# A change to a kernel

A Trainium2 kernel in raw Bass. Each change is traced through the code before it is run; then its result is given, and at the end why.

## The inputs

From the reference program:

~~~python
kernel_name = 'mk_adaln_ffn_d2_seqx_r4_35e4f6'
~~~

The reference program's inputs, by name, type and shape:

~~~text
x: float32 [8, 256, 1024]
itok_B_1_14: int32 [8]
itok_B_1_7: int32 [8]
L0_cond_weight: float32 [16, 1024, 1024]
L0_ffn_gamma: float32 [1024]
L0_ffn_beta: float32 [1024]
L0_ffn_w1: float32 [1024, 1024]
L0_ffn_b1: float32 [1024]
L0_ffn_w3: float32 [1024, 1024]
L0_ffn_b3: float32 [1024]
L1_cond_weight: float32 [1024, 1024]
L1_cond_bias: float32 [1024]
L1_cond_lora_a_weights: float32 [8, 16, 1024]
L1_cond_lora_b_weights: float32 [8, 1024, 16]
L1_cond_scaling_factors: float32 [8]
L1_ffn_W_res: float32 [16, 1024]
L1_ffn_W_pre: float32 [4, 1024]
L1_ffn_W_post: float32 [4, 1024]
L1_ffn_H_res_base: float32 [4, 4]
L1_ffn_H_pre_base: float32 [4]
L1_ffn_H_post_base: float32 [4]
L1_ffn_gate: float32 [1]
L1_ffn_W_branch: float32 [256, 256]
~~~

## The kernel

This version passes the check below. Parts that the changes do not touch are left out, as marked.

~~~python
from contextlib import ExitStack
import concourse.bass as bass
from concourse import mybir
F32 = mybir.dt.float32
F32R = mybir.dt.float32r
BF16 = mybir.dt.bfloat16
I32 = mybir.dt.int32
ALU = mybir.AluOpType
ACT = mybir.ActivationFunctionType
AX = mybir.AxisListType
P = 128
LN_EPS = 1e-5
RMS_EPS = 1.1920929e-07
QMAX = 127.0
Q_FLOOR = 1e-8
ROUND = 1.5 * 2.0 ** 23
INV_TAU = 10.0
SINKHORN = 50
def adaln_ffn(nc, x_tok, x_tr, cond_w, ids_cond, ids_lora, gamma, beta, w1, b1, w3, b3, base_w, base_w_nat,
              lora_a, lora_bt, lora_b_nat, bias_row, bias_col, scaling, head_w, head_base, gate, branch_w, out):
    NB, _, NTOK, D = x_tok.shape
    KC = D // P
    PAIRS = KC // 2
    S = NTOK * P
    NT = NB * NTOK
    H2 = D // 2
    NA, RANK = lora_bt.shape[0], lora_bt.shape[1]
    NS = 4
    C = D // NS
    NH = head_w.shape[2]
    NR = NS * NS
    LO, LZ = 2 * 32, 3 * 32
    VC = 32
    GROUP = NT // 2
    HG = GROUP // 2
    MIX = 4
    x1_dram = nc.dram_tensor("x1_scratch", (NT, P, D), F32).ap()
    r_dram = nc.dram_tensor("r_scratch", (NT, P, D), F32).ap()
    y_dram = nc.dram_tensor("y_scratch", (NT, P, D), F32).ap()
    sw_dram = nc.dram_tensor("wscale_scratch", (2, KC, P), F32).ap()
    c_dram = nc.dram_tensor("lorahead_scratch", (NA, RANK, NH), F32).ap()
    cb_dram = nc.dram_tensor("biashead_scratch", (1, NH), F32).ap()
    def wait(eng, sem, n):
        if isinstance(n, int) and n <= 0:
            return
        eng.wait_ge(sem, n)
    with ExitStack() as ctx:
        def sb_in(c, name, shape, dt):
            return c.enter_context(nc.sbuf_tensor(name, shape, dt))
        def sb(name, shape, dt):
            return sb_in(ctx, name, shape, dt)
        def sem(name):
            return ctx.enter_context(nc.semaphore(name))
        PS = ctx.enter_context(nc.psum_tensor("PS", [P, 8, H2], F32))
        T_BANK, O_BANK, LL_BANK, LG_BANK = 4, 6, 6, 7
        w_hi = [sb(f"w_hi{i}", [P, 2, D], F32R) for i in range(PAIRS)]
        w_lo = [sb(f"w_lo{i}", [P, 2, D], F32R) for i in range(PAIRS)]
        w_raw = [sb(f"w_raw{i}", [P, 2, D], F32) for i in range(2)]
        ident = sb("ident", [P, P], F32)
        av_hi = sb("av_hi", [P, KC, P], F32R)
# ... lines 61 to 67 left out
        def sa(name, shape, dt):
            return sb_in(part_a, name, shape, dt)
        x_raw = [sa(f"x_raw{i}", [P, 2, S], F32) for i in range(2)]
        x_hi = [sa(f"x_hi{i}", [P, 2, S], F32R) for i in range(PAIRS)]
        x_lo = [sa(f"x_lo{i}", [P, 2, S], F32R) for i in range(PAIRS)]
        w1q = sa("w1q", [P, KC, D], BF16)
        w3q = sa("w3q", [P, KC, D], BF16)
# ... lines 75 to 88 left out
        ST = len(stage)
# ... lines 90 to 123 left out
        hz = sb("hz", [P, NTOK, NH], F32)
        my = [w_raw[i // 2][:, i % 2, :] for i in range(MIX)]
        mr = [sb(f"mr{i}", [P, D], F32) for i in range(MIX)]
        md = [sb(f"md{i}", [P, D], F32) for i in range(2)]
# ... lines 128 to 136 left out
        wld = [sem(f"wld{i}") for i in range(2)]
        whi_done, wlo_done, l0_pair, l0_evac = sem("whi_done"), sem("wlo_done"), sem("l0_pair"), sem("l0_evac")
        ln_step, ln_sqrt, q1_done, q2_done = sem("ln_step"), sem("ln_sqrt"), sem("q1_done"), sem("q2_done")
        t1_done, e1_done, m1_done, o1_done = sem("t1_done"), sem("e1_done"), sem("m1_done"), sem("o1_done")
# ... lines 141 to 162 left out
        B_LOADS = 7
        NW = 2 * KC
        NST = 3 * KC
        LN_OPS = 13
        G_OPS = 3
        HD_OPS = 14
        K_OPS = 6
        SK_OPS = 12
        B_ITERS = 12
        @block.sync
        def _(sp):
            sp.dma_start(ids[0:1, 0, :], ids_cond).then_inc(ids_ld, 16)
            sp.dma_start(ids[0:1, 1, :], ids_lora).then_inc(ids_ld, 16)
            sp.wait_ge(ids_ld, 32)
            def load_w(s, pr, dyn=True):
                n = s * PAIRS + pr
                if dyn:
                    a = sp.value_load(ids[0:1, 0, bass.ds(s, 1)], min_val=0, max_val=cond_w.shape[0] - 1)
                wait(sp, wlo_done, n - 1)
                if dyn:
                    src = cond_w[bass.ds(a, 1), :, 2 * pr:2 * pr + 2, :].rearrange("a p c n -> (a p) c n")
                    sp.dma_start(w_raw[pr % 2][:, :, :], src).then_inc(wld[pr % 2], 16)
                    xs = x_tr[bass.ds(s, 1), :, 2 * pr:2 * pr + 2, :].rearrange("a p c n -> (a p) c n")
                    sp.dma_start(x_raw[pr % 2][:, :, :], xs).then_inc(wld[pr % 2], 16)
                else:
                    sp.dma_start(w_raw[pr % 2][:, :, :], base_w[:, 2 * pr:2 * pr + 2, :]).then_inc(wld[pr % 2], 16)
            def load_stage(m):
                if m >= ST and m - ST < NW:
                    sp.wait_ge(st_T, 2 * (m - ST + 1))
                elif m >= ST:
                    sp.wait_ge(v_mm, m - ST + 1 - NW)
                src = (w1, w3, base_w_nat)[m // KC]
                sp.dma_start(stage[m % ST], src[m % KC]).then_inc(st_ld[m % ST], 16)
            def load_xres(s):
                wait(sp, x1_done, NTOK * s)
                sp.dma_start(xres[:, :, :], x_tok[bass.ds(s, 1), :, :, :].rearrange("a p t n -> (a p) t n")).then_inc(xr_ld, 16)
            def store_x1(s, t):
                sp.wait_ge(x1_done, NTOK * s + t + 1)
                sp.dma_start(x1_dram[bass.ds(NTOK * s + t, 1), :, :].rearrange("a p n -> (a p) n"),
                             x1buf[t][:, :]).then_inc(x1_st[t], 16)
            for n in range(2 * PAIRS):
                load_w(n // PAIRS, n % PAIRS)
                load_stage(2 * n)
                load_stage(2 * n + 1)
            for m in range(4 * PAIRS, NST):
                load_stage(m)
            sp.wait_ge(st_inv, NW)
            with nc.allow_non_contiguous_dma(reason="2048 scales, once"):
                sp.dma_start(sw_dram.rearrange("w c p -> p (w c)"), wsc[:, 1, :]).then_inc(swst, 16)
            sp.wait_ge(swst, 16)
# ... lines 213 to 222 left out
            sp.wait_ge(c_st, 32)
            def step_a(s, stream=True, store=True):
                if stream:
                    load_w(s + 1, 0)
                    load_w(s + 1, 1)
                if store:
                    store_x1(s - 2, 0)
                if stream:
                    load_w(s + 1, 2)
                if store:
                    store_x1(s - 2, 1)
                if stream:
                    load_w(s + 1, 3)
                if store:
                    load_xres(s - 1)
            load_w(2, 2)
            load_w(2, 3)
            with sp.Fori(2, NB - 1) as s:
                step_a(s)
            for pr in range(PAIRS):
                load_w(NB, pr, dyn=False)
            step_a(NB - 1, stream=False)
            step_a(NB, stream=False)
            store_x1(NB - 1, 0)
            store_x1(NB - 1, 1)
            def load_x1n(b, t):
                sp.wait_ge(x1_st[t], 16 * NB)
                wait(sp, xt_done, 4 * (b - 1) + 2 * t + 2)
                sp.dma_start(x1n[t][:, :], x1_dram[bass.ds(NTOK * b + t, 1), :, :].rearrange("a p n -> (a p) n")
                             ).then_inc(x1n_ld[t], 16)
            def load_lora(b):
                a = sp.value_load(ids[0:1, 1, bass.ds(b, 1)], min_val=0, max_val=NA - 1)
                wait(sp, a_lo, b)
                sp.dma_start(a_st[:, :, :], lora_a[bass.ds(a, 1), :, :, :].rearrange("a p c r -> (a p) c r")).then_inc(a_ld, 16)
                wait(sp, e_lo, b)
                for r in (0, 32, 64):
                    sp.dma_start(estage[r:r + RANK, 0:D], lora_bt[bass.ds(a, 1), :, :].rearrange("a r n -> (a r) n")).then_inc(e_ld, 16)
                    sp.dma_start(estage[r:r + RANK, D:D + NH], c_dram[bass.ds(a, 1), :, :].rearrange("a r n -> (a r) n")).then_inc(e_ld, 16)
                    sp.dma_start(e_scale[r:r + RANK, :], scaling[bass.ds(a, 1), :].to_broadcast([RANK, 1])).then_inc(e_ld, 16)
            def load_xr(b):
                for t in range(NTOK):
                    wait(sp, r_st[t], 16 * b)
                    sp.dma_start(xr[t][:, :], x1_dram[bass.ds(NTOK * b + t, 1), :, :].rearrange("a p n -> (a p) n")
                                 ).then_inc(xrb_ld, 16)
            def store_y(b):
                for t in range(NTOK):
                    sp.wait_ge(xp_step, 8 * b + 7 + t)
                    sp.dma_start(y_dram[bass.ds(NTOK * b + t, 1), :, :].rearrange("a p n -> (a p) n"), y[t][:, :]
                                 ).then_inc(y_st[t], 16)
            def store_r(b):
                for t in range(NTOK):
                    sp.wait_ge(rr_done, NTOK * b + t + 1)
                    sp.dma_start(r_dram[bass.ds(NTOK * b + t, 1), :, :].rearrange("a p n -> (a p) n"), xr[t][:, :]
                                 ).then_inc(r_st[t], 16)
            def step_b(b, first=False, last=False):
                if not first:
                    store_y(b - 1)
                if not last:
                    for t in range(NTOK):
                        load_x1n(b + 1, t)
                    load_lora(b + 1)
                if not first:
                    store_r(b - 1)
                load_xr(b)
            for t in range(NTOK):
                load_x1n(0, t)
            sp.wait_ge(b_set, 1)
            for r in (RANK, 32 + RANK, 64 + RANK):
                sp.dma_start(estage[r:r + 1, 0:D], bias_row).then_inc(b_ld, 16)
                sp.dma_start(estage[r:r + 1, D:D + NH], cb_dram).then_inc(b_ld, 16)
            sp.dma_start(wbst[:, :, :], branch_w).then_inc(b_ld, 16)
            load_lora(0)
            step_b(0, first=True)
            with sp.Fori(1, NB - 1) as b:
                step_b(b)
            step_b(NB - 1, last=True)
            def load_mix(j, i):
                sp.dma_start(my[i], y_dram[bass.ds(j, 1), :, :].rearrange("a p n -> (a p) n")).then_inc(my_ld[i], 16)
                sp.dma_start(mr[i][:, :], r_dram[bass.ds(j, 1), :, :].rearrange("a p n -> (a p) n")).then_inc(my_ld[i], 16)
            for t in range(NTOK):
                sp.wait_ge(y_st[t], 16 * (NB - 1))
                sp.wait_ge(r_st[t], 16 * (NB - 1))
            sp.wait_ge(wlo_done, PAIRS * (NB + 1))
            for i in range(MIX - 1):
                load_mix(i, i)
            store_y(NB - 1)
            store_r(NB - 1)
            for t in range(NTOK):
                sp.wait_ge(y_st[t], 16 * NB)
                sp.wait_ge(r_st[t], 16 * NB)
            def store_mix(j, i):
                sp.wait_ge(mx_step, j + 1)
                sp.dma_start(out[bass.ds(j, 1), :, :].rearrange("a p n -> (a p) n"), mr[i][:, :]).then_inc(o_st[i], 16)
            def turns(jp, first=False, last=False):
                for i in range(MIX):
                    store_mix(jp * MIX + i, i)
                    if last and i >= 1:
                        continue
                    if not (first and i == 0):
                        sp.wait_ge(o_st[i - 1], 16 * jp if i == 0 else (jp + 1) * 16)
                    load_mix(jp * MIX + (i + MIX - 1), (i - 1) % MIX)
            turns(0, first=True)
            with sp.Fori(1, NT // MIX - 1) as jp:
                turns(jp)
            turns(NT // MIX - 1, last=True)
            for i in range(MIX):
                sp.wait_ge(o_st[i], NT // MIX * 16)
        @block.gpsimd
        def _(pool):
            nc.gpsimd.memset(ident[:, :], 0.0).then_inc(id_zero, 1)
            pool.wait_ge(id_zero, 1)
            nc.gpsimd.affine_select(out=ident[:, :], in_=ident[:, :], compare_op=ALU.not_equal, fill=1.0,
                                    base=0, pattern=[[-1, P]], channel_multiplier=1).then_inc(id_set, 1)
            def split_lo(s, pr, x=True):
                n = s * PAIRS + pr
                pool.wait_ge(whi_done, n + 1)
                if x:
                    nc.gpsimd.tensor_tensor(x_lo[pr][:, :, :], x_raw[pr % 2][:, :, :], x_hi[pr][:, :, :], ALU.subtract)
                nc.gpsimd.tensor_tensor(w_lo[pr][:, :, :], w_raw[pr % 2][:, :, :], w_hi[pr][:, :, :],
                                        ALU.subtract).then_inc(wlo_done, 1)
            def add_b3(s):
                pool.wait_ge(xr_ld, 16 * (s + 1))
                for t in range(NTOK):
                    nc.gpsimd.tensor_tensor(xres[:, t, :], xres[:, t, :], vecs[:, V_B3, :], ALU.add).then_inc(xb3_done, 1)
            def stream(s, x=True, b3=True):
                split_lo(s, 0, x)
                split_lo(s, 1, x)
                if b3:
                    add_b3(s - 2)
                split_lo(s, 2, x)
                split_lo(s, 3, x)
            stream(0, b3=False)
            stream(1, b3=False)
            pool.wait_ge(vec_ld, 16 * 4)
            with pool.Fori(2, NB) as s:
                stream(s)
            stream(NB, x=False)
            add_b3(NB - 1)
            def lora_lo(b):
                pool.wait_ge(a_hi, b + 1)
                nc.gpsimd.tensor_tensor(av_lo[:, :, 0:RANK], a_st[:, :, :], av_hi[:, :, 0:RANK],
                                        ALU.subtract).then_inc(a_lo, 1)
            with pool.Fori(0, NB) as b:
                lora_lo(b)
            def mix_add(j, i):
                for r in range(NS):
                    pool.wait_ge(mp_done, j * NS + (r + 1))
                    if r:
                        pool.wait_ge(ma_done, j * (NS - 1) + r)
                    nc.gpsimd.tensor_tensor(mr[i][:, :], mr[i][:, :], md[r % 2][:, :],
                                            ALU.add).then_inc(ma_done if r < NS - 1 else mx_step, 1)
            def mix_add_last(jj, i):
                pool.wait_ge(mp_done, jj + (NS * GROUP + 1))
                nc.gpsimd.tensor_tensor(mr[i][:, :], mr[i][:, :], md[i % 2][:, :], ALU.add).then_inc(ma_done, 1)
            with pool.Fori(0, GROUP // MIX) as jp:
                for i in range(MIX):
                    mix_add(jp * MIX + i, i)
            with pool.Fori(0, GROUP // MIX) as jp:
                for i in range(MIX):
                    mix_add_last(jp * MIX + i, i)
        @block.scalar
        def _(act):
            def split_hi(s, pr, x=True, later=0):
                n = s * PAIRS + pr
                act.wait_ge(wld[pr % 2], 32 * (2 * s + pr // 2 + 1) - 16 * later)
                wait(act, l0_pair, n - PAIRS + 1)
                if x:
                    nc.scalar.activation(x_hi[pr][:, :, :], x_raw[pr % 2][:, :, :], ACT.Copy)
                nc.scalar.activation(w_hi[pr][:, :, :], w_raw[pr % 2][:, :, :], ACT.Copy).then_inc(whi_done, 1)
            def evac_stage(m):
                wq = (w1q, w3q)[m // KC]
                for h in range(2):
                    act.wait_ge(st_T, 2 * m + h + 1)
                    nc.scalar.activation(wq[:, 4 * h:4 * h + 4, (m % KC) * P:(m % KC + 1) * P],
                                         PS[:, T_BANK + h, :].rearrange("p (c n) -> p c n", c=4),
                                         ACT.Identity, bias=round_c[:, 1:2]).then_inc(st_ev, 1)
            act.wait_ge(ones_set, 1)
            for pr in range(PAIRS):
                split_hi(0, pr)
                if pr < 2:
                    evac_stage(2 * pr)
                    evac_stage(2 * pr + 1)
                if pr == 2:
                    for v, src in ((V_GAMMA, gamma), (V_BETA, beta), (V_B1, b1), (V_B3, b3)):
                        act.dma_start(vecs[:, v, :], src.to_broadcast([P, D])).then_inc(vec_ld, 16)
                    act.dma_start(w24[:, :, :], head_w).then_inc(misc_ld, 16)
                    act.dma_start(bcol[:, :], bias_col).then_inc(misc_ld, 16)
                    act.dma_start(hbase[:, :], head_base.to_broadcast([P, NH])).then_inc(misc_ld, 16)
                    act.dma_start(gate_c[:, 0:1], gate.to_broadcast([P, 1])).then_inc(misc_ld, 16)
                    act.dma_start(bnat[:, :], lora_b_nat).then_inc(misc_ld, 16)
            for pr in range(2):
                evac_stage(2 * pr + 4)
                evac_stage(2 * pr + 5)
                split_hi(1, pr)
            def evac_l0(s, t):
                act.wait_ge(l0_pair, PAIRS * (s + 1))
                wait(act, t1_done, 4 * (s - 1) + 2 * t + 2)
                nc.scalar.activation(hbuf[t][:, :].rearrange("p (b n) -> p b n", b=2), PS[:, 2 * t:2 * t + 2, :],
                                     ACT.Copy).then_inc(l0_evac, 1)
            def ln_root(s, t):
                j = NTOK * s + t
                act.wait_ge(ln_step, LN_OPS * j + 4)
                nc.scalar.activation(lnst[:, t, 3:4], lnst[:, t, 2:3], ACT.Sqrt).then_inc(ln_sqrt, 1)
            def quant1(s, t):
                act.wait_ge(ln_step, LN_OPS * (NTOK * s + t + 1))
                nc.scalar.activation(hbuf[t][:, :], hbuf[t][:, :], ACT.Identity, bias=round_c[:, 0:1],
                                     scale=lnst[:, t, 9:10]).then_inc(q1_done, 1)
            def gelu(s, t):
                act.wait_ge(g_pre, NTOK * s + t + 1)
                nc.scalar.activation(gbuf[t][:, :], gbuf[t][:, :], ACT.Gelu).then_inc(g_act, 1)
            def quant2(s, t):
                act.wait_ge(g_step, G_OPS * (NTOK * s + t + 1))
                nc.scalar.activation(gbuf[t][:, :], gbuf[t][:, :], ACT.Identity, bias=round_c[:, 0:1],
                                     scale=q2st[:, t, 2:3]).then_inc(q2_done, 1)
# ... lines 437 to 449 left out
            for m in range(KC, NW):
                evac_stage(m)
                if m in (KC + 1, KC + 3):
                    split_hi(1, PAIRS - 2 + m // (KC + 2))
            act.wait_ge(v_mm, KC)
            act.wait_ge(c_mm, 2)
# ... lines 456 to 460 left out
            nc.scalar.activation(av_hi[:, :, VC:VC + NH], PS[:, 5, 0:KC * NH].rearrange("p (c n) -> p c n", c=KC), ACT.Copy).then_inc(v_hi, 1)
            def step_a(s, l0=True, w1_=True, w3_=True, stream=True):
                if w1_:
                    ln_root(s - 1, 0)
                if w3_:
                    evac_T(s - 2, 0, 3)
                if stream:
                    split_hi(s + 1, 0)
                if w1_:
                    quant1(s - 1, 0)
                    ln_root(s - 1, 1)
                if w3_:
                    evac_T(s - 2, 1, 3)
                if stream:
                    split_hi(s + 1, 1)
                if w1_:
                    quant1(s - 1, 1)
                    evac_T(s - 1, 0, 1)
                if stream:
                    split_hi(s + 1, 2)
                if w1_:
                    evac_T(s - 1, 1, 1)
                    gelu(s - 1, 0)
                if stream:
                    split_hi(s + 1, 3)
                if w1_:
                    quant2(s - 1, 0)
                if l0:
                    evac_l0(s, 0)
                    evac_l0(s, 1)
                if w1_:
                    gelu(s - 1, 1)
                    quant2(s - 1, 1)
            step_a(1, w3_=False)
            with act.Fori(2, NB - 1) as s:
                step_a(s)
            step_a(NB - 1, stream=False)
            for pr in range(PAIRS):
                split_hi(NB, pr, x=False, later=pr // 2 + 1)
            step_a(NB, l0=False, stream=False)
            step_a(NB + 1, l0=False, w1_=False, stream=False)
            def evac_xT(b, t):
                for h in range(2):
                    act.wait_ge(xt_done, 4 * b + 2 * t + h + 1)
                    wait(act, l1_done, 4 * (b - 1) + 2 * t + 2)
                    nc.scalar.activation(xT_hi[:, 4 * h:4 * h + 4, t * P:(t + 1) * P],
                                         PS[:, T_BANK + h, :].rearrange("p (c n) -> p c n", c=4), ACT.Copy).then_inc(xh_done, 1)
            def lora_hi(b):
                act.wait_ge(a_ld, 16 * (b + 1))
                wait(act, ll_done, b)
                nc.scalar.activation(av_hi[:, :, 0:RANK], a_st[:, :, :], ACT.Copy).then_inc(a_hi, 1)
            def stack_hi(b):
                act.wait_ge(e_ld, 16 * 9 * (b + 1))
                wait(act, l1_done, 4 * b)
                wait(act, lg_done, b)
                nc.scalar.activation(es[0:LZ, :], estage[:, :], ACT.Copy, scale=e_scale[:, 0:1]).then_inc(e_hi, 1)
            def evac_ll(b):
                act.wait_ge(ll_done, b + 1)
                nc.scalar.activation(fbuf[:, :], PS[:, LL_BANK, 0:S], ACT.Copy)
                nc.scalar.activation(ls[0:RANK, :], PS[0:RANK, LL_BANK, 0:S], ACT.Copy)
                nc.scalar.activation(ls[32:32 + RANK, :], PS[0:RANK, LL_BANK, 0:S], ACT.Copy).then_inc(f_done, 1)
            def evac_y(b, t):
                for h in range(2):
                    act.wait_ge(l1_done, 4 * b + 2 * t + h + 1)
                    wait(act, y_st[t], 16 * b)
                    nc.scalar.activation(y[t][:, h * H2:(h + 1) * H2], PS[:, 2 * t + h, :], ACT.Copy).then_inc(y_ev, 1)
            def square(b, t):
                act.wait_ge(y_ev, 4 * b + 2 * t + 2)
                nc.scalar.activation(sq[:, :], y[t][:, :], ACT.Square, accum_out=hd[:, 0, t:t + 1]).then_inc(ss_done, 1)
            def head_root(b):
                act.wait_ge(hd_step, HD_OPS * b + 1)
                nc.scalar.activation(hd[:, 2, :], hd[:, 1, :], ACT.Sqrt).then_inc(hd_sqrt, 1)
            def head_exp(b):
                act.wait_ge(hd_step, HD_OPS * b + 11)
                nc.scalar.activation(hp[:, :, :, :], sm[:, :, :, :], ACT.Exp).then_inc(hd_exp, 1)
            def evac_xp(b):
                act.wait_ge(xpT_done, b + 1)
                wait(act, br_done, b)
                nc.scalar.activation(xpT_hi[:, :, :, :], PS[:, LG_BANK, :].rearrange("p (t c n) -> p t c n", t=NTOK, c=2),
                                     ACT.Copy).then_inc(xph_done, 1)
            for t in range(NTOK):
                evac_xT(0, t)
            def step_b(b, first=False, last=False):
                stack_hi(b)
                evac_ll(b)
# ... lines 546 to 563 left out
            def exponentials(g):
                act.wait_ge(sk_step, SK_OPS * g + 2)
                nc.scalar.activation(hres[g][:, :, :, :], skz[:, :, :, :], ACT.Exp, scale=INV_TAU).then_inc(sk_exp, 1)
                act.wait_ge(sk_step, SK_OPS * g + 3)
                nc.scalar.activation(ska[:, 1], ska[:, 0], ACT.Ln).then_inc(sk_exp, 1)
                act.wait_ge(sk_step, SK_OPS * g + 6)
                nc.scalar.activation(hres[g][:, :, :, :], hres[g][:, :, :, :], ACT.Exp).then_inc(sk_exp, 1)
            step_b(0, first=True)
            with act.Fori(1, NB // 2) as b:
                step_b(b)
            exponentials(0)
            with act.Fori(NB // 2, NB - 1) as b:
                step_b(b)
            step_b(NB - 1, last=True)
            evac_xp(NB - 1)
            def products(g, j, i, r, slot):
                for q in range(NS):
                    ins = nc.scalar.activation(md[slot][:, q * C:(q + 1) * C], my[i][:, r * C:(r + 1) * C], ACT.Copy,
                                               scale=hflat[g][:, bass.ds(j * NR + q * NS + r, 1)])
                ins.then_inc(mp_done, 1)
            def mix_mul(jp, i, first=False):
                act.wait_ge(my_ld[i], jp * 32 + 32)
                for r in range(NS):
                    if r >= 2:
                        act.wait_ge(ma_done, (jp * MIX + i) * (NS - 1) + (r - 1))
                    elif not (first and i == 0):
                        act.wait_ge(ma_done if r == 0 else mx_step,
                                    (jp * MIX + i) * (NS - 1) if r == 0 else jp * MIX + i)
                    products(0, jp * MIX + i, i, r, r % 2)
            def mix_mul_last(jp, i, first=False):
                act.wait_ge(my_ld[i], jp * 32 + 32 * (GROUP // MIX + 1))
                if not (first and i < 2):
                    act.wait_ge(ma_done, jp * MIX + ((NS - 1) * GROUP + i - 1))
                products(1, jp * MIX + i, i, NS - 1, i % 2)
            act.wait_ge(sk_step, SK_OPS)
            exponentials(1)
            for i in range(MIX):
                mix_mul(0, i, first=True)
            with act.Fori(1, GROUP // MIX) as jp:
                for i in range(MIX):
                    mix_mul(jp, i)
            act.wait_ge(mx_step, GROUP)
            act.wait_ge(sk_step, SK_OPS * 2)
            for i in range(MIX):
                mix_mul_last(0, i, first=True)
            with act.Fori(1, GROUP // MIX) as jp:
                for i in range(MIX):
                    mix_mul_last(jp, i)
        @block.tensor
        def _(pe):
            pe.wait_ge(id_set, 1)
            def l0(s, pr):
                pe.wait_ge(wlo_done, s * PAIRS + pr + 1)
                if pr == 0:
                    wait(pe, l0_evac, NTOK * s)
                for c in range(2):
                    for t in range(NTOK):
                        for xs, ws in ((x_hi, w_hi), (x_hi, w_lo), (x_lo, w_hi)):
                            for h in range(2):
                                mm = pe.matmul(PS[:, 2 * t + h, :], xs[pr][:, c, t * P:(t + 1) * P],
                                               ws[pr][:, c, h * H2:(h + 1) * H2],
                                               start=(pr == 0 and c == 0 and xs is x_hi and ws is w_hi),
                                               stop=(pr == PAIRS - 1 and c == 1 and xs is x_lo))
                mm.then_inc(l0_pair, 1)
            def stage_T(m):
                pe.wait_ge(st_q, m + 1)
                for h in range(2):
                    wait(pe, st_ev, 2 * (m - 1) + h + 1)
                    for c in range(4):
                        tr = pe.transpose(PS[:, T_BANK + h, c * P:(c + 1) * P],
                                          stage[m % ST][:, (4 * h + c) * P:(4 * h + c + 1) * P], ident[:, :])
                    tr.then_inc(st_T, 1)
            def t_bank_free(s, t, which, h):
                if t == 1:
                    pe.wait_ge(e1_done if which == 1 else e3_done, 4 * s + h + 1)
                elif which == 1:
                    wait(pe, e3_done, 4 * (s - 1) + 2 + h + 1)
                else:
                    pe.wait_ge(e1_done, 4 * s + 2 + h + 1)
            def o_bank_free(s, t, which, h):
                if t == 1:
                    pe.wait_ge(o1_done if which == 1 else o3_done, 4 * s + h + 1)
                elif which == 1:
                    wait(pe, o3_done, 4 * (s - 1) + 2 + h + 1)
                else:
                    pe.wait_ge(o1_done, 4 * s + 2 + h + 1)
            def transposes(s, t, which):
                q, done, src = (q1_done, t1_done, hbuf) if which == 1 else (q2_done, t3_done, gbuf)
                pe.wait_ge(q, NTOK * s + t + 1)
                for h in range(2):
                    t_bank_free(s, t, which, h)
                    for c in range(4):
                        tr = pe.transpose(PS[:, T_BANK + h, c * P:(c + 1) * P],
                                          src[t][:, (4 * h + c) * P:(4 * h + c + 1) * P], ident[:, :])
                    tr.then_inc(done, 1)
            def product(s, t, which):
                ev, done, wq = (e1_done, m1_done, w1q) if which == 1 else (e3_done, m3_done, w3q)
                pe.wait_ge(ev, 4 * s + 2 * t + 2)
                for h in range(2):
                    o_bank_free(s, t, which, h)
                    for c in range(KC):
                        mm = pe.matmul(PS[:, O_BANK + h, :], qT[t][:, c, :], wq[:, c, h * H2:(h + 1) * H2],
                                       start=(c == 0), stop=(c == KC - 1))
                    mm.then_inc(done, 1)
            for pr in range(PAIRS):
                stage_T(2 * pr)
                stage_T(2 * pr + 1)
                l0(0, pr)
            for m in range(2 * PAIRS, NW):
                stage_T(m)
            pe.wait_ge(misc_ld, 5 * 16)
# ... lines 675 to 690 left out
            tr.then_inc(v_T, 1)
            def step_a(s, l0_=True, w1_=True, w3_=True):
                if w3_:
                    transposes(s - 2, 0, 3)
                if l0_:
                    l0(s, 0)
                if w3_:
                    product(s - 2, 0, 3)
                    transposes(s - 2, 1, 3)
                if l0_:
                    l0(s, 1)
                if w3_:
                    product(s - 2, 1, 3)
                if w1_:
                    transposes(s - 1, 0, 1)
                if l0_:
                    l0(s, 2)
                if w1_:
                    product(s - 1, 0, 1)
                    transposes(s - 1, 1, 1)
                if l0_:
                    l0(s, 3)
                if w1_:
                    product(s - 1, 1, 1)
            pe.wait_ge(c_sb, 2)
            pe.wait_ge(v_lo, 1)
            step_a(1, w3_=False)
            with pe.Fori(2, NB) as s:
                step_a(s)
            step_a(NB, l0_=False)
            step_a(NB + 1, l0_=False, w1_=False)
            def x_transposes(b, t):
                pe.wait_ge(x1n_ld[t], 16 * (b + 1))
                for h in range(2):
                    n = 4 * b + 2 * t + h
                    wait(pe, xl_done, n - 1)
                    for c in range(4):
                        tr = pe.transpose(PS[:, T_BANK + h, c * P:(c + 1) * P],
                                          x1n[t][:, (4 * h + c) * P:(4 * h + c + 1) * P], ident[:, :])
                    tr.then_inc(xt_done, 1)
# ... lines 731 to 739 left out
            def base(b, t, h):
                wait(pe, y_ev, 4 * (b - 1) + 2 * t + h + 1)
                pe.wait_ge(xl_done, 4 * b + 2 * t + 2)
                for c in range(KC):
                    for xx, ws in ((xT_hi, w_hi), (xT_hi, w_lo), (xT_lo, w_hi)):
                        pe.matmul(PS[:, 2 * t + h, :], xx[:, c, t * P:(t + 1) * P],
                                  ws[c // 2][:, c % 2, h * H2:(h + 1) * H2],
                                  start=(c == 0 and xx is xT_hi and ws is w_hi), stop=False)
            def low_rank(b, t, h):
                pe.wait_ge(ls_done, b + 1)
                pe.wait_ge(e_lo, b + 1)
                pe.matmul(PS[:, 2 * t + h, :], ls[:, t * P:(t + 1) * P], es[:, h * H2:(h + 1) * H2],
                          start=False, stop=True).then_inc(l1_done, 1)
            def heads(b):
                wait(pe, xpl_done, b)
                for t in range(NTOK):
                    pe.matmul(PS[:, LG_BANK, t * NH:(t + 1) * NH], fbuf[:, t * P:(t + 1) * P], ident[:, VC:VC + NH],
                              start=True, stop=False)
                    mm = pe.matmul(PS[:, LG_BANK, t * NH:(t + 1) * NH], ls[:, t * P:(t + 1) * P], es[:, D:D + NH],
                                   start=False, stop=True)
                mm.then_inc(lg_done, 1)
            def branch_transposes(b):
                for t in range(NTOK):
                    pe.wait_ge(xp_step, 8 * b + 7 + t)
                    for c in range(2):
                        tr = pe.transpose(PS[:, LG_BANK, (2 * t + c) * P:(2 * t + c + 1) * P], xp[t][:, c * P:(c + 1) * P],
                                          ident[:, :])
                tr.then_inc(xpT_done, 1)
# ... lines 768 to 776 left out
            for t in range(NTOK):
                x_transposes(0, t)
            pe.wait_ge(wlo_done, PAIRS * (NB + 1))
            def step_b(b, first=False, last=False):
                base(b, 0, 0)
                low_and_heads(b)
# ... lines 783 to 796 left out
                if not last:
                    x_transposes(b + 1, 1)
            step_b(0, first=True)
            with pe.Fori(1, NB - 1) as b:
                step_b(b)
            step_b(NB - 1, last=True)
            branch_transposes(NB - 1)
            branch(NB - 1)
        @block.vector
        def _(dve):
# ... lines 807 to 810 left out
            def quantise_stage(m):
                for u in (m, m + 1):
                    dve.wait_ge(st_ld[u % ST], 16 * (u // ST + 1))
                    nc.vector.tensor_reduce(wsc[:, 0, u:u + 1], stage[u % ST], AX.X, ALU.max,
                                            apply_absolute_value=True).then_inc(st_max, 1)
                for u in (m, m + 1):
                    dve.wait_ge(st_max, 2 * m + 1 + u - m)
                    nc.vector.tensor_scalar(wsc[:, 1, u:u + 1], wsc[:, 0, u:u + 1], 1.0 / QMAX, Q_FLOOR,
                                            ALU.mult, ALU.max).then_inc(st_max, 1)
                for u in (m, m + 1):
                    dve.wait_ge(st_max, 2 * m + 3 + u - m)
                    nc.vector.reciprocal(wsc[:, 2, u:u + 1], wsc[:, 1, u:u + 1]).then_inc(st_inv, 1)
                for u in (m, m + 1):
                    dve.wait_ge(st_inv, u + 1)
                    nc.vector.tensor_scalar(stage[u % ST], stage[u % ST], wsc[:, 2, u:u + 1], ROUND,
                                            ALU.mult, ALU.add).then_inc(st_q, 1)
            def layer_norm(s, t):
                k = LN_OPS * (NTOK * s + t)
                h = hbuf[t]
                dve.wait_ge(l0_evac, NTOK * s + t + 1)
                nc.vector.bn_stats(bnst[:, t, 0:6], h[:, 0:H2]).then_inc(ln_step, 1)
                nc.vector.bn_stats(bnst[:, t, 6:12], h[:, H2:D]).then_inc(ln_step, 1)
                dve.wait_ge(ln_step, k + 2)
                nc.vector.memset(lnst[:, t, 10:11], 0.0)
                nc.vector.bn_aggr(lnst[:, t, 0:2], bnst[:, t, :]).then_inc(ln_step, 1)
                dve.wait_ge(ln_step, k + 3)
                nc.vector.tensor_scalar(lnst[:, t, 2:3], lnst[:, t, 1:2], LN_EPS, None, ALU.add).then_inc(ln_step, 1)
                nc.vector.scalar_tensor_tensor(out=h[:, :], in0=h[:, :], scalar=lnst[:, t, 0:1], in1=vecs[:, V_GAMMA, :],
                                               op0=ALU.subtract, op1=ALU.mult).then_inc(ln_step, 1)
                dve.wait_ge(ln_sqrt, NTOK * s + t + 1)
                nc.vector.reciprocal(lnst[:, t, 4:5], lnst[:, t, 3:4]).then_inc(ln_step, 1)
                dve.wait_ge(ln_step, k + 6)
                nc.vector.tensor_scalar(lnst[:, t, 5:6], lnst[:, t, 4:5], lnst[:, t, 4:5], lnst[:, t, 2:3],
                                        ALU.mult, ALU.mult).then_inc(ln_step, 1)
                dve.wait_ge(ln_step, k + 7)
                nc.vector.tensor_scalar(lnst[:, t, 5:6], lnst[:, t, 5:6], -0.5, 1.5, ALU.mult, ALU.add).then_inc(ln_step, 1)
                dve.wait_ge(ln_step, k + 8)
                nc.vector.tensor_scalar(lnst[:, t, 6:7], lnst[:, t, 5:6], lnst[:, t, 4:5], None, ALU.mult).then_inc(ln_step, 1)
                dve.wait_ge(ln_step, k + 9)
                nc.vector.scalar_tensor_tensor(out=h[:, :], in0=h[:, :], scalar=lnst[:, t, 6:7], in1=vecs[:, V_BETA, :],
                                               op0=ALU.mult, op1=ALU.add).then_inc(ln_step, 1)
                dve.wait_ge(ln_step, k + 10)
                nc.vector.tensor_reduce(lnst[:, t, 7:8], h[:, :], AX.X, ALU.max, apply_absolute_value=True).then_inc(ln_step, 1)
                dve.wait_ge(ln_step, k + 11)
                nc.vector.tensor_scalar(lnst[:, t, 8:9], lnst[:, t, 7:8], 1.0 / QMAX, Q_FLOOR,
                                        ALU.mult, ALU.max).then_inc(ln_step, 1)
                dve.wait_ge(ln_step, k + 12)
                nc.vector.reciprocal(lnst[:, t, 9:10], lnst[:, t, 8:9]).then_inc(ln_step, 1)
            def finish_w1(s, t):
                j = NTOK * s + t
                g = gbuf[t]
                wait(dve, t3_done, 4 * (s - 1) + 2 * t + 2)
                for h in range(2):
                    dve.wait_ge(m1_done, 2 * j + h + 1)
                    nc.vector.scalar_tensor_tensor(out=g[:, h * H2:(h + 1) * H2], in0=PS[:, O_BANK + h, :],
                                                   scalar=lnst[:, t, 8:9], in1=vecs[:, V_SW1, h * H2:(h + 1) * H2],
                                                   op0=ALU.mult, op1=ALU.mult).then_inc(o1_done, 1)
                dve.wait_ge(o1_done, 2 * j + 2)
                nc.vector.tensor_tensor(g[:, :], g[:, :], vecs[:, V_B1, :], ALU.add).then_inc(g_pre, 1)
                dve.wait_ge(g_act, j + 1)
                nc.vector.tensor_reduce(q2st[:, t, 0:1], g[:, :], AX.X, ALU.max, apply_absolute_value=True).then_inc(g_step, 1)
                dve.wait_ge(g_step, G_OPS * j + 1)
                nc.vector.tensor_scalar(q2st[:, t, 1:2], q2st[:, t, 0:1], 1.0 / QMAX, Q_FLOOR,
                                        ALU.mult, ALU.max).then_inc(g_step, 1)
                dve.wait_ge(g_step, G_OPS * j + 2)
                nc.vector.reciprocal(q2st[:, t, 2:3], q2st[:, t, 1:2]).then_inc(g_step, 1)
            def finish_w3(s, t):
                j = NTOK * s + t
                wait(dve, x1_st[t], 16 * s)
                for h in range(2):
                    dve.wait_ge(m3_done, 2 * j + h + 1)
                    nc.vector.scalar_tensor_tensor(out=x1buf[t][:, h * H2:(h + 1) * H2], in0=PS[:, O_BANK + h, :],
                                                   scalar=q2st[:, t, 1:2], in1=vecs[:, V_SW3, h * H2:(h + 1) * H2],
                                                   op0=ALU.mult, op1=ALU.mult).then_inc(o3_done, 1)
                dve.wait_ge(o3_done, 2 * j + 2)
                dve.wait_ge(xb3_done, j + 1)
                nc.vector.tensor_tensor(x1buf[t][:, :], x1buf[t][:, :], xres[:, t, :], ALU.add).then_inc(x1_done, 1)
            for m in range(0, NW, 2):
                quantise_stage(m)
            dve.wait_ge(v_hi, 1)
            nc.vector.tensor_tensor(av_lo[:, :, VC:VC + NH], PS[:, 5, 0:KC * NH].rearrange("p (c n) -> p c n", c=KC),
                                    av_hi[:, :, VC:VC + NH], ALU.subtract).then_inc(v_lo, 1)
            dve.wait_ge(vec_ld, 16 * 4)
            dve.wait_ge(swld, 32)
            def step_a(s, w1_=True, w3_=True):
                if w1_:
                    layer_norm(s - 1, 0)
                if w3_:
                    finish_w3(s - 2, 0)
                if w1_:
                    layer_norm(s - 1, 1)
                if w3_:
                    finish_w3(s - 2, 1)
                if w1_:
                    finish_w1(s - 1, 0)
                    finish_w1(s - 1, 1)
            step_a(1, w3_=False)
            with dve.Fori(2, NB + 1) as s:
                step_a(s)
            step_a(NB + 1, w1_=False)
            def lo_xT(b, t):
                for h in range(2):
                    dve.wait_ge(xh_done, 4 * b + 2 * t + h + 1)
                    nc.vector.tensor_tensor(xT_lo[:, 4 * h:4 * h + 4, t * P:(t + 1) * P],
                                            PS[:, T_BANK + h, :].rearrange("p (c n) -> p c n", c=4),
                                            xT_hi[:, 4 * h:4 * h + 4, t * P:(t + 1) * P], ALU.subtract).then_inc(xl_done, 1)
            def lo_stacks(b):
                dve.wait_ge(e_hi, b + 1)
                nc.vector.scalar_tensor_tensor(out=es[32:64, :], in0=estage[32:64, :], scalar=e_scale[32:64, 0:1],
                                               in1=es[32:64, :], op0=ALU.mult, op1=ALU.subtract).then_inc(e_lo, 1)
                dve.wait_ge(f_done, b + 1)
                nc.vector.tensor_tensor(ls[LO:LO + RANK, :], PS[0:RANK, LL_BANK, 0:S], ls[0:RANK, :],
                                        ALU.subtract).then_inc(ls_done, 1)
            def softmaxes(b):
                k = HD_OPS * b
                n = [0]
                def link(ins):
                    n[0] += 1
                    ins.then_inc(hd_step, 1)
                    dve.wait_ge(hd_step, k + n[0])
                dve.wait_ge(ss_done, NTOK * (b + 1))
                nc.vector.tensor_scalar(hd[:, 1, :], hd[:, 0, :], 1.0 / D, RMS_EPS, ALU.mult, ALU.add).then_inc(hd_step, 1)
                n[0] += 1
                dve.wait_ge(hd_sqrt, b + 1)
                link(nc.vector.reciprocal(hd[:, 3, :], hd[:, 2, :]))
                link(nc.vector.tensor_tensor(hd[:, 4, :], hd[:, 3, :], hd[:, 3, :], ALU.mult))
                link(nc.vector.tensor_tensor(hd[:, 4, :], hd[:, 4, :], hd[:, 1, :], ALU.mult))
                link(nc.vector.tensor_scalar(hd[:, 4, :], hd[:, 4, :], -0.5, 1.5, ALU.mult, ALU.add))
                link(nc.vector.tensor_tensor(hd[:, 5, :], hd[:, 4, :], hd[:, 3, :], ALU.mult))
                dve.wait_ge(lg_done, b + 1)
                for t in range(NTOK):
                    nc.vector.scalar_tensor_tensor(out=hz[:, t, :], in0=PS[:, LG_BANK, t * NH:(t + 1) * NH],
                                                   scalar=hd[:, 5, t:t + 1], in1=hbase[:, :],
                                                   op0=ALU.mult, op1=ALU.add).then_inc(hd_step, 1)
                n[0] += 2
                dve.wait_ge(hd_step, k + n[0])
                hl = hz[:, :, NR:NH].rearrange("p t (k i) -> p t k i", k=2)
                nc.vector.tensor_copy(zall[:, bass.ds(NTOK * b, NTOK), :], hz[:, :, :]).then_inc(hd_step, 1)
                n[0] += 1
                link(nc.vector.tensor_reduce(smr[:, 0, :].rearrange("p (t k) -> p t k", t=NTOK), hl, AX.X, ALU.max))
                nc.vector.tensor_tensor(sm[:, :, :, :], hl, smr[:, 0, :].rearrange("p (t k i) -> p t k i", t=NTOK, i=1)
                                        .to_broadcast([P, NTOK, 2, NS]), ALU.subtract).then_inc(hd_step, 1)
                n[0] += 1
                assert n[0] == 11
                dve.wait_ge(hd_exp, b + 1)
                link(nc.vector.tensor_reduce(smr[:, 1, :].rearrange("p (t k) -> p t k", t=NTOK), hp[:, :, :, :], AX.X, ALU.add))
                link(nc.vector.reciprocal(smr[:, 2, :], smr[:, 1, :]))
                link(nc.vector.tensor_tensor(hp[:, :, :, :], hp[:, :, :, :], smr[:, 2, :].rearrange("p (t k i) -> p t k i", t=NTOK, i=1)
                                             .to_broadcast([P, NTOK, 2, NS]), ALU.mult))
                assert n[0] == HD_OPS
            def gather(b):
                wait(dve, xpT_done, b)
                for t in range(NTOK):
                    nc.vector.tensor_scalar(xp[t][:, :], y[t][:, 0:C], hp[:, t, 0, 0:1], None, ALU.mult).then_inc(xp_step, 1)
                for r in range(1, NS):
                    for t in range(NTOK):
                        dve.wait_ge(xp_step, 8 * b + 2 * r + t - 1)
                        nc.vector.scalar_tensor_tensor(out=xp[t][:, :], in0=y[t][:, r * C:(r + 1) * C],
                                                       scalar=hp[:, t, 0, r:r + 1], in1=xp[t][:, :],
                                                       op0=ALU.mult, op1=ALU.add).then_inc(xp_step, 1)
            def lo_xp(b):
                dve.wait_ge(xph_done, b + 1)
                nc.vector.tensor_tensor(xpT_lo[:, :, :, :], PS[:, LG_BANK, :].rearrange("p (t c n) -> p t c n", t=NTOK, c=2),
                                        xpT_hi[:, :, :, :], ALU.subtract).then_inc(xpl_done, 1)
            def distribute(b):
                dve.wait_ge(xrb_ld, 16 * NTOK * (b + 1))
# ... lines 977 to 994 left out
            dve.wait_ge(wb_split, 1)
            nc.vector.tensor_tensor(wb_lo[:, :, :], wbst[:, :, :], wb_hi[:, :, :], ALU.subtract).then_inc(wb_split, 1)
            dve.wait_ge(misc_ld, 5 * 16)
            nc.vector.tensor_scalar(gate_c[:, 1:2], gate_c[:, 0:1], -1.0, None, ALU.mult).then_inc(gate_step, 1)
# ... lines 999 to 1005 left out
            def rows(v, n):
                return v.rearrange("p t (i o) -> p t i o", o=1).to_broadcast([P, n, NS, NS])
            def cols(v, n):
                return v.rearrange("p t (o j) -> p t o j", o=1).to_broadcast([P, n, NS, NS])
            chain = [slice(i * HG, (i + 1) * HG) for i in range(2)]
            def sk_link(ins, n):
                ins.then_inc(sk_step, 1)
                dve.wait_ge(sk_step, n)
            def sinkhorn_start(g):
# ... lines 1015 to 1017 left out
                sk_link(nc.vector.tensor_reduce(ska[:, 0], z, AX.X, ALU.max), k + 1)
                sk_link(nc.vector.tensor_tensor(skz[:, :, :, :], z, rows(ska[:, 0], GROUP), ALU.subtract), k + 2)
                dve.wait_ge(sk_exp, 3 * g + 1)
                sk_link(nc.vector.tensor_reduce(ska[:, 0], hr[:, :, :, :], AX.X, ALU.add), k + 3)
                dve.wait_ge(sk_exp, 3 * g + 2)
                sk_link(nc.vector.scalar_tensor_tensor(out=skz[:, :, :, :], in0=skz[:, :, :, :], scalar=INV_TAU,
                                                       in1=rows(ska[:, 1], GROUP), op0=ALU.mult, op1=ALU.subtract), k + 4)
                sk_link(nc.vector.tensor_reduce(ska[:, 0], skz[:, :, :, :].rearrange("p t i j -> p t j i"), AX.X, ALU.max), k + 5)
                sk_link(nc.vector.tensor_tensor(hr[:, :, :, :], skz[:, :, :, :], cols(ska[:, 0], GROUP), ALU.subtract), k + 6)
                dve.wait_ge(sk_exp, 3 * g + 3)
                sk_link(nc.vector.tensor_reduce(ska[:, 0], hr[:, :, :, :].rearrange("p t i j -> p t j i"), AX.X, ALU.add), k + 7)
# ... lines 1029 to 1050 left out
            def iterations(g, it, n):
                for u in range(n):
                    half(it * K_OPS + (g * K0 + K_OPS * u + 2), True)
                    half(it * K_OPS + (g * K0 + K_OPS * u + 5), False)
            def sinkhorn_finish(g):
                k = SK_OPS * g
# ... lines 1057 to 1068 left out
                nc.vector.tensor_scalar(diag, diag, gate_c[:, 3:4], None, ALU.add).then_inc(sk_step, 1)
            def step_b(b, first=False, last=False, sink=False):
                def share(i):
                    if sink:
                        n = B_ITERS // 4
                        iterations(0, (b - NB // 2) * B_ITERS + i * n, n)
# ... lines 1075 to 1088 left out
                share(3)
            step_b(0, first=True)
            with dve.Fori(1, NB // 2) as b:
                step_b(b)
            sinkhorn_start(0)
            with dve.Fori(NB // 2, NB - 1) as b:
                step_b(b, sink=True)
            step_b(NB - 1, last=True, sink=True)
            iterations(0, NB // 2 * B_ITERS, SINKHORN - 1 - NB // 2 * B_ITERS)
            sinkhorn_finish(0)
            lo_xp(NB - 1)
            distribute(NB - 1)
            sinkhorn_start(1)
            with dve.Fori(0, (SINKHORN - 1) // 7) as it:
                iterations(1, it * 7, 7)
            sinkhorn_finish(1)
            dve.wait_ge(sk_step, SK_OPS * 2)
            def mix(jj, i):
                dve.wait_ge(ma_done, jj + ((NS - 1) * GROUP + 1))
                for r in range(NS - 1):
# ... lines 1109 to 1113 left out
                    if r < 2:
                        dve.wait_ge(mx_acc, jj * 2 + (r + 1))
            with dve.Fori(0, GROUP // MIX) as jp:
                for i in range(MIX):
                    mix(jp * MIX + i, i)
_OUT = (16, 128, 1024)
def kernel(**inputs):
    import numpy as np
    import concourse.bacc as bacc
    from concourse.bass_utils import run_bass_kernel_spmd
    I = {k: np.asarray(v) for k, v in inputs.items()}
    def blocks(a):
        a = a.reshape(*a.shape[:-2], a.shape[-2] // P, P, a.shape[-1])
        return np.swapaxes(a, -3, -2)
# ... lines 1128 to 1132 left out
    arrays = {
# ... lines 1134 to 1142 left out
        "w3": I["L0_ffn_w3"].reshape(d // P, P, d),
        "b3": I["L0_ffn_b3"].reshape(1, d),
        "base_w": blocks(I["L1_cond_weight"].T),
        "base_w_nat": I["L1_cond_weight"].reshape(d // P, P, d),
# ... lines 1147 to 1157 left out
    }
    nc = bacc.Bacc("TRN2", target_bir_lowering=False, num_devices=1)
    args = {}
    for name in list(arrays):
        arrays[name] = np.ascontiguousarray(arrays[name])
        args[name] = nc.dram_tensor(f"{name}_dram", arrays[name].shape, mybir.dt.from_np(arrays[name].dtype),
                                    kind="ExternalInput").ap()
    args["out"] = nc.dram_tensor("out_dram", _OUT, F32, kind="ExternalOutput").ap()
# ... lines 1166 to 1169 left out
~~~

## The check

Each version is built for the chip and then run in the instruction-level simulator with its race detector on. The run must end, and the outputs must be finite and agree with the reference within bounds. A version can fail by a data race, a semaphore race, a deadlock, NaN or inf, wrong values, a read of memory that it has not written, or a refusal by the build. The simulator fills memory that was never written with NaN and refuses most reads of bytes that still belong to an earlier tile.

## Change 1, to the kernel above

~~~diff
--- before.py
+++ after.py
@@ -333,31 +333,13 @@
             pool.wait_ge(id_zero, 1)
             nc.gpsimd.affine_select(out=ident[:, :], in_=ident[:, :], compare_op=ALU.not_equal, fill=1.0,
                                     base=0, pattern=[[-1, P]], channel_multiplier=1).then_inc(id_set, 1)
-            def split_lo(s, pr, x=True):
-                n = s * PAIRS + pr
-                pool.wait_ge(whi_done, n + 1)
-                if x:
-                    nc.gpsimd.tensor_tensor(x_lo[pr][:, :, :], x_raw[pr % 2][:, :, :], x_hi[pr][:, :, :], ALU.subtract)
-                nc.gpsimd.tensor_tensor(w_lo[pr][:, :, :], w_raw[pr % 2][:, :, :], w_hi[pr][:, :, :],
-                                        ALU.subtract).then_inc(wlo_done, 1)
             def add_b3(s):
                 pool.wait_ge(xr_ld, 16 * (s + 1))
                 for t in range(NTOK):
                     nc.gpsimd.tensor_tensor(xres[:, t, :], xres[:, t, :], vecs[:, V_B3, :], ALU.add).then_inc(xb3_done, 1)
-            def stream(s, x=True, b3=True):
-                split_lo(s, 0, x)
-                split_lo(s, 1, x)
-                if b3:
-                    add_b3(s - 2)
-                split_lo(s, 2, x)
-                split_lo(s, 3, x)
-            stream(0, b3=False)
-            stream(1, b3=False)
             pool.wait_ge(vec_ld, 16 * 4)
-            with pool.Fori(2, NB) as s:
-                stream(s)
-            stream(NB, x=False)
-            add_b3(NB - 1)
+            with pool.Fori(0, NB) as s:
+                add_b3(s)
             def lora_lo(b):
                 pool.wait_ge(a_hi, b + 1)
                 nc.gpsimd.tensor_tensor(av_lo[:, :, 0:RANK], a_st[:, :, :], av_hi[:, :, 0:RANK],
@@ -885,29 +867,48 @@
                 dve.wait_ge(o3_done, 2 * j + 2)
                 dve.wait_ge(xb3_done, j + 1)
                 nc.vector.tensor_tensor(x1buf[t][:, :], x1buf[t][:, :], xres[:, t, :], ALU.add).then_inc(x1_done, 1)
+            def split_lo(s, pr, x=True):
+                n = s * PAIRS + pr
+                dve.wait_ge(whi_done, n + 1)
+                if x:
+                    nc.vector.tensor_tensor(x_lo[pr][:, :, :], x_raw[pr % 2][:, :, :], x_hi[pr][:, :, :], ALU.subtract)
+                nc.vector.tensor_tensor(w_lo[pr][:, :, :], w_raw[pr % 2][:, :, :], w_hi[pr][:, :, :],
+                                        ALU.subtract).then_inc(wlo_done, 1)
             for m in range(0, NW, 2):
                 quantise_stage(m)
+                split_lo(m // KC, m // 2 % PAIRS)
             dve.wait_ge(v_hi, 1)
             nc.vector.tensor_tensor(av_lo[:, :, VC:VC + NH], PS[:, 5, 0:KC * NH].rearrange("p (c n) -> p c n", c=KC),
                                     av_hi[:, :, VC:VC + NH], ALU.subtract).then_inc(v_lo, 1)
             dve.wait_ge(vec_ld, 16 * 4)
             dve.wait_ge(swld, 32)
-            def step_a(s, w1_=True, w3_=True):
+            def step_a(s, w1_=True, w3_=True, stream=True, x=True):
                 if w1_:
                     layer_norm(s - 1, 0)
+                if stream:
+                    split_lo(s + 1, 0, x)
                 if w3_:
                     finish_w3(s - 2, 0)
                 if w1_:
                     layer_norm(s - 1, 1)
+                if stream:
+                    split_lo(s + 1, 1, x)
                 if w3_:
                     finish_w3(s - 2, 1)
+                if stream:
+                    split_lo(s + 1, 2, x)
                 if w1_:
                     finish_w1(s - 1, 0)
+                if stream:
+                    split_lo(s + 1, 3, x)
+                if w1_:
                     finish_w1(s - 1, 1)
             step_a(1, w3_=False)
-            with dve.Fori(2, NB + 1) as s:
+            with dve.Fori(2, NB - 1) as s:
                 step_a(s)
-            step_a(NB + 1, w1_=False)
+            step_a(NB - 1, x=False)
+            step_a(NB, stream=False)
+            step_a(NB + 1, w1_=False, stream=False)
             def lo_xT(b, t):
                 for h in range(2):
                     dve.wait_ge(xh_done, 4 * b + 2 * t + h + 1)
~~~

### Trace

1. The hunks, in order.
 - Gpsimd block: `split_lo` and `stream` are removed (`x_lo`, `w_lo`, wait on `whi_done`, increment of `wlo_done`). `add_b3(s)` now runs in one loop over s = 0..NB-1 after `vec_ld`.
 - Vector block: `split_lo` is added with the same body on `nc.vector`, once after each `quantise_stage(m)`.
 - `step_a` on vector gains four `split_lo(s + 1, pr, x)` calls, between `layer_norm`, `finish_w3` and `finish_w1`.
 - Vector loop bounds: `Fori(2, NB + 1)` becomes `Fori(2, NB - 1)`, followed by `step_a(NB - 1, x=False)`, `step_a(NB, stream=False)` and `step_a(NB + 1, w1_=False, stream=False)`.
 - No shape or allocation changes. `_OUT` gives NT = 16. The code names t = 0 and 1, so NTOK = 2 and NB = 8. D = 1024 gives KC = 8, PAIRS = 4, NW = 16.

2. Legality of the moved operands. `w_raw` is F32, `w_hi` and `w_lo` are F32R, all in SBUF on 128 partitions. By the Trainium skill's VectorE page, a hang needs two SBUF inputs starting in different quadrants; both inputs here start at partition 0. Closed.

3. Could a new write of `x_lo` or `w_lo` meet a TensorE read of the old pair? `split_lo(s+1, pr)` waits `whi_done >= 4(s+1)+pr+1`. That increment follows `wait(act, l0_pair, n - PAIRS + 1)` in `split_hi`, so `l0(s, pr)` has finished. For s=1, pr=0: n=8, `whi_done` 9, behind `l0_pair` 5. The new values are read behind `wlo_done`, which the second subtract increments; the first subtract is ahead of it on the same queue, and the skill calls VectorE strict FIFO. Raw buffer reuse stays behind `wait(sp, wlo_done, n - 1)`: n=10 waits 9, so n=8 has been read. Closed.

4. Gpsimd after the removal. `add_b3(s)` keeps `xr_ld >= 16*(s+1)` and the wait on `vec_ld`. `load_xres` of a later s waits `x1_done` NTOK*s, so `xres` is not overwritten before `finish_w3` has consumed it. The eight trips give `xb3_done` 16, the last count `finish_w3(7, 1)` needs. Closed.

5. Can the startup interleave stall? The indices `m // KC, m // 2 % PAIRS` give (0,0)..(0,3) for m = 0..6 and (1,0)..(1,3) for m = 8..14.
 - m=0: `split_lo(0,0)` needs `whi_done` 1, the first scalar work after `ones_set`.
 - m=4: `whi_done` 3 comes after `evac_stage(3)`, which needs `stage_T(3)`, hence `st_q` 4 (given at m=2) and `l0(0,0)` (`wlo_done` 1). All earlier.
 - m=12: `whi_done` 7 comes after `evac_stage(9)`, needing `st_q` 10, given at m=8. `load_w` n=6 waits `wlo_done` 5, given at m=8.
 - m=14: `whi_done` 8 comes after `evac_stage(11)`, needing `st_q` 12, given at m=10.
 The length ST of the stage ring is in a left-out line. With at least two slots, quantising at m needs transposes no later than stage m-1, which earlier trips have enabled. No stall appears.

6. First `step_a(1, w3_=False)`. Vector: LN(0,0), split(2,0), LN(0,1), split(2,1), split(2,2), w1(0,0), split(2,3), w1(0,1). Scalar: `ln_root(0,0)`, `split_hi(2,0)`, `quant1(0,0)`, `ln_root(0,1)`, `split_hi(2,1)`, `quant1(0,1)`, `evac_T(0,0,1)`, `split_hi(2,2)`, `evac_T(0,1,1)`, `gelu(0,0)`, `split_hi(2,3)`.
 Each split on vector needs only scalar work ahead of its `split_hi`, and that work needs only earlier vector work. split(2,3) waits behind `gelu(0,0)`, whose `g_pre` comes from w1(0,0), placed before it. Closes.

7. Middle trip s=4. split(5,0) waits `whi_done` 21. On scalar `split_hi(5,0)` follows `ln_root(3,0)` and `evac_T(2,0,3)`, whose TensorE transposes use last trip's `q2_done`. split(5,2) needs `load_w` n=22, which waits `wlo_done` 21 (split(5,0)) and sits on the sync queue after `store_x1(2,0)`, which needs `finish_w3(2,0)`; both are earlier on vector. split(5,3) needs n=23, which waits `wlo_done` 22 and sits behind `store_x1(2,1)`; also earlier. The steady loop runs.

8. The end of the stream. Vector's loop covers s = 2..6, then `step_a(7, x=False)` runs with `stream=True`: LN(6,0), then `split_lo(8, 0, False)`, with `dve.wait_ge(whi_done, 33)`. Does the scalar queue give the 33rd increment by then?
 The scalar block has `act.Fori(2, NB - 1)` (s = 2..6), then `step_a(NB - 1, stream=False)`, and only after it `split_hi(NB, pr, x=False, later=pr // 2 + 1)`. Its increments so far: 4 for sample 0, 4 for sample 1, 4 for each of s = 1..6, which is 32. The 33rd is `split_hi(8,0)`, behind all of scalar's `step_a(7)`.

9. What that scalar `step_a(7, stream=False)` needs. It runs `ln_root(6,0)`, `evac_T(5,0,3)`, `quant1(6,0)` (`ln_step` 13*13 = 169, reached by LN(6,0)), then `ln_root(6,1)`. There j = 2*6+1 = 13 and the wait is `ln_step >= 13*13 + 4 = 173`.
 The increments 170..173 come from `layer_norm(6, 1)`. On vector that call stands after `split_lo(8, 0)` and `finish_w3(5, 0)`. So vector waits for `whi_done` 33 with `ln_step` at 169, while scalar waits for `ln_step` 173 with `whi_done` at 32.

10. Could anything else break this cycle? `whi_done` is incremented only in `split_hi`. A hidden extra call would have shifted the counts n + 1 that the passing gpsimd code relied on. `ln_step` comes only from `layer_norm`, one at a time in vector order. Before the change, the wait for `split_hi(NB, ...)` stood on gpsimd, off the vector queue. The bodies of `evac_T` are left out, but scalar being blocked sooner would not help either.

11. Weighing. Memory ordering of the moved subtracts holds (steps 3 and 4), so no race appears ahead of the stall. The cycle in steps 8 and 9 does not depend on timing: every schedule reaches vector's `step_a(7)` and stops there. The forecast is a deadlock between the vector and scalar queues near the end of part A, with nothing wrong met earlier.

Verdict before the run: it deadlocks (chance of passing: 2 in 100).

### Result

The version deadlocked.

~~~text
DeadlockException: Deadlock detected!
simulate(): machine quiescent with 9 timeline(s) still parked — deadlock:
  Core 0: DVE waits for ACT, ACT waits for DVE.
  The program has branches, so an instruction said to be still to come may never run.
  Core 0: DVE is stuck at I-3955 (TensorTensor, kernel.py:875): whi_done (Sem130) is 32 and must be >= 33. ACT I-1343 (Activation, kernel.py:373) would add 1, but comes 21 instructions after I-1309, where ACT is stuck; 3 more instructions would add to it.
  Core 0: ACT is stuck at I-1309 (Activation, kernel.py:407): ln_step (Sem134) is 169 and must be >= 173. DVE I-3965 (BNStats, kernel.py:813) would add 1, but comes 6 instructions after I-3955, where DVE is stuck; 38 more instructions would add to it.
  Core 0: SP is stuck at I-458 (DMACopy, kernel.py:188): wlo_done (Sem131) is 32 and must be >= 33. DVE I-3955 (TensorTensor, kernel.py:875) would add 1, but DVE is stuck at it; 3 more instructions would add to it.
  Core 0: PE is stuck at I-2518 (EventSemaphore, just before kernel.py:647): e3_done (Sem143) is 22 and must be >= 24. ACT I-1312 (Activation, kernel.py:427) would add 1, but comes 2 instructions after I-1309, where ACT is stuck; 9 more instructions would add to it.
  Core 0: PL is stuck at I-837 (TensorTensor, kernel.py:339): xr_ld (Sem149) is 96 and must be >= 112. SP
~~~

## Trying a fix

Steps 8 and 9: DVE parks in `split_lo(8, 0)` with `whi_done` 32 against 33, while ACT's `ln_root(6, 1)` sees `ln_step` 169 against 173. DVE must finish `step_a(NB - 1)` first, then run the four base splits before `step_a(NB)`, matching ACT's queue.

~~~diff
--- before.py
+++ after.py
@@ -907,5 +907,7 @@
             with dve.Fori(2, NB - 1) as s:
                 step_a(s)
-            step_a(NB - 1, x=False)
+            step_a(NB - 1, stream=False)
+            for pr in range(PAIRS):
+                split_lo(NB, pr, x=False)
             step_a(NB, stream=False)
             step_a(NB + 1, w1_=False, stream=False)
~~~

DVE's trip 7 then needs only `wlo_done` 32, so ACT reaches `split_hi(8, 0)`. The splits raise `wlo_done` to 33 and 34, releasing SP's last two weight loads before `load_xres(6)` is needed; `finish_w3(6, 0)` comes later on DVE. The final count stays 36. The risk is a fault in part B, whose buffer placement is partly left out, but the moved subtracts keep every guard, so passing is likely. Chance of passing: 92 in 100.

The patched version passed the check.

The pass confirms that vector's step 7 completes without the base splits and that part B runs; the patched version was not run on a chip. The patch cures the fault. It gives up the interleaving of four base splits with that step. Calling `split_hi(NB, ...)` inside scalar's step 7 is another, untried place. DVE's need for `wlo_done` 32 in step 7 is indirect: `l0(7, 3)` on TensorE awaits that count, `evac_l0(7, 0)` on scalar awaits `l0(7, 3)`, and `gelu(6, 1)`, whose `g_act` `finish_w1(6, 1)` awaits, stands behind it.

## Why change 1 failed

The deciding rule is in-order issue: the Trainium skill's TensorE page calls ACT and DVE strict FIFO, so a wait on vector holds back every later vector instruction. In the passing kernel the base splits stood on gpsimd, so their wait did not hold back `layer_norm`. A chip would hang too by that rule (not run).

The trace in hindsight. Steps 8 and 9 decided it, and they hold. The result settles the doubt in step 5, which rested on the left-out value of ST: the run got through startup and the steady loop and stopped at the predicted trip. Step 10 allowed for the unprinted `evac_T`; the message shows scalar past `evac_T(5, 0, 3)` and stopped at `ln_root(6, 1)`. The memory-order closings in steps 3 and 4 are supported by the patched version only for the simulator.

To carry over. When waits move from one engine's queue to another, compare the peeled last trips on both producer and consumer queues: an item that the producer issues after its whole trip must not be awaited in the middle of the consumer's same trip, ahead of work that the producer needs.
